# A change to a kernel

A Trainium2 kernel in raw Bass. Each change is traced through the code before it is run; then its result is given, and at the end why.

## The inputs

From the reference program:

~~~python
kernel_name = 'mk_sandwich_d1_jaxref_r8_2bfc5d'
~~~

The reference program's inputs, by name, type and shape:

~~~text
L0_attn_x: float32 [8, 512, 128]
L0_attn_wq: float32 [1, 128, 128]
L0_attn_wk: float32 [1, 128, 128]
L0_attn_wv: float32 [1, 128, 128]
L0_attn_wo: float32 [1, 128, 128]
L0_ffn_g1: float32 [128]
L0_ffn_g2: float32 [128]
L0_ffn_w_down: float32 [128, 64]
L0_ffn_wq: float32 [64, 64]
L0_ffn_wk: float32 [64, 64]
L0_ffn_wv: float32 [64, 64]
L0_ffn_w_up: float32 [64, 128]
L0_ffn_router_w: float32 [128, 8]
L0_ffn_w1: float32 [8, 128, 256]
L0_ffn_w2: float32 [8, 256, 128]
L0_ffn_w3: float32 [8, 128, 256]
~~~

## The kernel

This version passes the check below. Parts that the changes do not touch are left out, as marked.

~~~python
from contextlib import ExitStack
import concourse.bass as bass
from concourse import mybir
F32 = mybir.dt.float32
U32 = mybir.dt.uint32
BF16 = mybir.dt.bfloat16
ACT = mybir.ActivationFunctionType
ALU = mybir.AluOpType
AX = mybir.AxisListType.X
P = 128
NB = 8
T = 512
NT = T // P
D = 128
L = 64
H = 16
HD = L // H
R = 4
G = H // R
SLOTS = 8
NE = 8
F = 256
FH = F // P
EPS = 1e-5
SCALE_A = 1.0 / D
SCALE_B = HD ** -0.5
A_BLOCKS = (((0, 0), (1, 0), (2, 0), (3, 0)), ((1, 1), (2, 1), (3, 1), (3, 3)), ((2, 2), (3, 2)))
PV_STEPS = ("m_pv0", "m_pv1", "f_pv2", "f_pv3")
O_STEPS = ("m_o0", "f_o1", "f_o2", "f_o3")
MAX_JOBS = [(3, r, 1) for r in range(R)] + [(2, r, 1) for r in range(R)] + [(1, 0, 2), (1, 2, 2), (0, 0, R)]
PT_AT = {0: 0, 1: 512, 3: 896}
EXPS = R + 1
ORDER = {
# ... lines 34 to 59 left out
FILL_ORDER = {
# ... lines 61 to 72 left out
SECOND_ORDER = {
# ... lines 74 to 88 left out
LEAD_ORDER = {
# ... lines 90 to 111 left out
TRAIL_ORDER = {
# ... lines 113 to 136 left out
DRAIN_ORDER = {
# ... lines 138 to 157 left out
LAST_ORDER = {
# ... lines 159 to 175 left out
LISTS = {"a": FILL_ORDER, "ap": SECOND_ORDER, "apm": LEAD_ORDER, "pmf": TRAIL_ORDER, "mf": DRAIN_ORDER, "f": LAST_ORDER}
def steps(stages, engine):
    return [s for s in LISTS.get(stages, ORDER)[engine].split() if s[0] in stages or s[:4] in ("warm", "tile", "plan", "paus")]
def is_max(job):
    return job[1:3] == "_x"
def max_name(g, n):
    return f"m_x{g}_{n}" if g else f"p_x{n}"
def jobs(stages):
    return [s for s in steps(stages, "PE") if "_e" not in s and s[:4] not in ("warm", "tile", "plan")]
NTOK = NB * T
TOP = 2
ROW = D + 2
REGION = NTOK + P
TILES = (TOP * NTOK + NE * (P - 1)) // P
SPARE = TILES - TOP * NTOK // P
FULL = NTOK // P
BUFS = 8
E_CREDIT = BUFS
SOON = 4
EARLY = SOON * NE - (NE - 1)
LATE = TILES - EARLY
POWS = 5
PADS_AT = 21
GROUPS = {0: EARLY, EARLY: 24, EARLY + 24: LATE - 24}
EARLY_PAD, LATE_PAD = -(-EARLY // 4) * 4, -(-LATE // 4) * 4
DIFF_AT, SEL_AT, PLACE_AT, ROUTE_OPS = 12, 13, 21, 23
PAUSE, PAUSES = 400, 6
CREDIT = 1
N_FIRST, N_SECOND, N_CONSTS, N_WEIGHTS, N_FILLS = 4, 6, 13, 2 + NE, 6
ROUND = float(1 << 23)
FINAL_AT = [41 + 5 * b for b in range(NB - 1)]
LOAD_AT, SUM_AT, STATS_AT, MEAN_AT, POW_AT, CENTRE_AT, OUT_AT, STORE_AT = 3, 1, 2, 3, 3, 4, 9, 20
def tiles_before_end_of(b):
    return EARLY + NE if b < SOON - 1 else NE * (b + 1) + NE - 1
def due(n, lag):
    b = (n - lag - FINAL_AT[0]) // 5
    return b if 0 <= b < NB - 1 and FINAL_AT[b] + lag == n else None
def left(lag):
    return [b for b in range(NB) if b == NB - 1 or FINAL_AT[b] + lag > TILES]
KZ_WORDS = 2 * G * R * T // 2
KZ_FIRST = KZ_WORDS // 4
class Tile:
    def __init__(self, u, c):
        self.u, self.c, self.n = u, c, BUFS * u + c
        self.buf, self.half, self.turn = c % BUFS, c % 2, u + c // BUFS
    def __add__(self, d):
        return Tile(self.u, self.c + d)
    def exists(self):
        return not isinstance(self.n, int) or 0 <= self.n < TILES
def tile_step(k, body, begin=lambda first, count: None):
    if k in GROUPS:
        begin(k, GROUPS[k])
    body(Tile(0, k - 2))
class Batch:
    def __init__(self, n, parity):
        self.n, self.parity, self.now = n, parity, n + 1
class Rings:
    def __init__(self, full, free, order, before):
        self.full, self.free, self.before = full, free, before
        self.order = ([j for j in order if is_max(j)], [j for j in order if not is_max(j)])
    def index(self, job):
        ring = not is_max(job)
        return self.order[ring].index(job) + self.before[ring][1]
    def bank(self, job):
        return self.index(job) % 2 + (0 if is_max(job) else 2)
    def turns(self, job):
        return self.index(job) // 2
    def count(self, job):
        return self.turns_before(self.bank(job)) + self.turns(job) + 1
    def turns_before(self, bank):
        return self.before[bank // 2][0]
def wait(eng, sem, value):
    if not (isinstance(value, int) and value <= 0):
        eng.wait_ge(sem, value)
def program(nc, x, wq_a, wk_a, wv_a, wo_a, g1, g2, w_down, wq_b, wk_b, wv_b, w_up, router_w,
            w1, w2, w3, cos_a, sin_a, cos_b, sin_b, ident_f, future, future_t, first_slot, region_at,
            full_tiles, tile_numbers, up_to, result_at, before, padding, out):
    with ExitStack() as ctx:
        def sb(name, shape, dt=F32):
            return ctx.enter_context(nc.sbuf_tensor(name, shape, dt))
        def ps(name, shape, dt=F32):
            return ctx.enter_context(nc.psum_tensor(name, shape, dt))
        def sem(name):
            return ctx.enter_context(nc.semaphore(name))
# ... lines 260 to 313 left out
        k_rows = sb("k_rows", [P, NT, H, SLOTS, HD], BF16)
# ... lines 315 to 320 left out
        pT = sb("pT", [P, 2, EXPS, 2 * T])
# ... lines 322 to 347 left out
        place_f = sb("place_f", [P, TOP, NT])
        place_u = sb("place_u", [P, TOP, NT], U32)
        def carve(tensor, shapes):
            views, at = [], 0
            for shape in shapes:
                size, names = 1, " ".join(f"d{n}" for n in range(len(shape)))
                for n in shape:
                    size *= n
                view = tensor[:, at:at + size]
                views.append(view.rearrange(f"p ({names}) -> p {names}",
                                            **{f"d{n}": v for n, v in enumerate(shape)}))
                at += -(-size // 4) * 4
            return views
        kz_words = kz[:, :, :, :, :].rearrange("p a g r t -> p a (g r t)").bitcast(F32)
        [w13] = carve(kz_words[:, 0, :], [[NE, 2 * F]])
        [w2_sb] = carve(a_p[:, :, :].rearrange("p t k -> p (t k)"), [[NE, FH, D]])
        x_rows, x_T, gate_col, pad_f, pad_uf, read_early, read_late = carve(
            a_qkv[:, :, :].rearrange("p t d -> p (t d)"),
            [[BUFS, ROW], [2, D], [BUFS], [NE], [NE], [2, EARLY_PAD], [2, LATE_PAD]])
        silu, hid, hid_T = carve(a_work[:, :, :].rearrange("p n w -> p (n w)"), [[2, F]] * 3)
        [y_rows] = carve(k_rows[:, :, :, :, :].rearrange("p t h s d -> p (t h s d)").bitcast(F32), [[BUFS, D]])
        [le] = carve(a_qT[:, :], [[NB, NE, NE]])
        up_to_sb, tiles_up, bound, lens, sums_at, ends, from_end, at_end = carve(
            a_kT[:, :], [[NE, NE], [(NB + 1) * NE], [(NB + 1) * NE], [NB * NE], [NB], [NB * NE + 1], [NB * NE + 2],
                         [NB * NE + 1]])
        change, parts_of, sums, tile_row, tile_at, tile_soon, whole, taken, within, shares = carve(
            a_xT[:, :], [[2, NB * NE + 1], [2, NB * NE + 1], [2], [1], [2], [2], [NE], [NE], [SOON * NE + 1],
                         [SOON * NE]])
        yin = [half.rearrange("p (n t d) -> p n t d", n=TOP, t=NT)
               for flat, count in ((kz_words[:, 1, :], 4),
                                   (q_rows[:, :, :, :, :, :].rearrange("p a t h s d -> p (a t h s d)").bitcast(F32), 2),
                                   (qT1[:, :, :, :].rearrange("p a g t -> p (a g t)").bitcast(F32), 2))
               for half in (flat[:, n * TOP * NT * D:(n + 1) * TOP * NT * D] for n in range(count))]
        pad_u, soon_u, early_u, late_u = (v.bitcast(U32) for v in (pad_uf, tile_soon, read_early, read_late))
        masks_in = pT[:, 0, 0, 0:3 * P].rearrange("p (n k) -> p n k", n=3)
        future_in, future_t_in, before_in = (masks_in[:, n, :] for n in range(3))
        dest = sb("dest", [P, BUFS], U32)
        pause = sb("pause", [P, PAUSE])
        token_rows = nc.dram_tensor("token_rows", (NE * REGION + SPARE * P, ROW), F32).ap()
        tile_table = nc.dram_tensor("tile_table", (2, EARLY), U32).ap()
        result_rows = nc.dram_tensor("result_rows", (TOP * NTOK + (NE + SPARE) * P, D), F32).ap()
        small = ps("small", [P, 4, T])
        wide = ps("wide", [P, 2, 2 * T])
        small_full = [sem(f"small_full{i}") for i in range(4)]
        small_free = [sem(f"small_free{i}") for i in range(4)]
        wide_full = [sem(f"wide_full{i}") for i in range(2)]
        wide_free = [sem(f"wide_free{i}") for i in range(2)]
        first_in = sem("first_in")
        second_in = sem("second_in")
        masks_done = sem("masks_done")
        consts_in = sem("consts_in")
        weights_in = sem("weights_in")
# ... lines 400 to 408 left out
                 "sq_done", "m_ms", "m_rs", "m_t"]
        names += ["q_" + n for n in ("rope1", "rope", "part1", "rest1", "part2", "rest2", "part3")]
        S = {n: sem("s_" + n) for n in names}
        kz_in = sem("kz_in")
        route = sem("route")
        sent = sem("sent")
        paused = sem("paused")
        tables_done = sem("tables_done")
        tiles_placed = sem("tiles_placed")
        tiles_read = sem("tiles_read")
        pads_done = sem("pads_done")
        spare_in = sem("spare_in")
        tables_in = sem("tables_in")
        pad_in = sem("pad_in")
        x_in = [sem(f"x_in{i}") for i in range(BUFS)]
        y_out = [sem(f"y_out{i}") for i in range(BUFS)]
        xT_full, xT_free, h_full, e_silu, hid_done, hT_full, hT_free, y_full, y_free, dest_done = (
            sem("e_" + n) for n in ("xT_full", "xT_free", "h_full", "silu", "hid_done", "hT_full", "hT_free",
                                    "y_full", "y_free", "dest_done"))
        yin_in = [sem(f"yin_in{i}") for i in range(NB)]
        pair_sum = sem("pair_sum")
        y_sum = sem("y_sum")
        soon_placed = sem("soon_placed")
        soon_out = sem("soon_out")
        soon_in = sem("soon_in")
        rows_at = sem("rows_at")
        cut = sem("cut")
        inv_done = sem("inv_done")
        filled = sem("filled")
        ones_set = sem("ones_set")
        top_exp = sem("top_exp")
# ... lines 440 to 448 left out
        FIRST = ("a", "ap", "apm", "apmf")
        LOOP = "apmf"
        LAST = ("pmf", "mf", "f")
        LOOPED = (len(FIRST), NB)
        def jobs_before(i):
            before = [j for k in range(i) for j in jobs((*FIRST, *[LOOP] * (NB - len(FIRST)), *LAST)[k])]
            maxima = sum(map(is_max, before))
            return [(n // 2, n % 2) for n in (maxima, len(before) - maxima)]
        def iterations(eng, body):
            def one(stages, i, parity, before):
                batch = {s: Batch(i - n, (parity - n) % 2) if s in stages else None for n, s in enumerate("apmf")}
                body(stages, batch["a"], batch["p"], batch["m"], batch["f"],
                     Rings(small_full, small_free, jobs(stages), before))
# ... lines 462 to 479 left out
        def wide_turns(m, w):
            return m.n * (G * EXPS // 2) + (w // 2 + CREDIT)
        def read_table(eng, table, first, count, top_value):
            return nc.values_load_multi_w_load_instructions(
                table[0:1, first:first + count], (eng.engine,), min_val=0, max_val=top_value,
                skip_runtime_bounds_check_because="the tables are built within these bounds")[1]
        def read_tiles(eng, kind, first, count, top_value):
            table, at = (early_u, first) if first < EARLY else (late_u, first - EARLY)
            return enumerate(read_table(eng, table[:, kind, :], at, count, top_value), first)
        def y_bank(tile):
            return wide[:, 1, T:T + D] if tile.n < EARLY else small[:, 2 + tile.half, 0:D]
        def first(batch):
            return isinstance(batch.n, int) and batch.n == 0
        def in_fill(batch):
            return isinstance(batch.n, int) and batch.n < 2
        def p_in_fill(batch):
            return isinstance(batch.n, int) and batch.n == 0
        def rotate_p(eng, ring, p, kinds, chain):
# ... lines 498 to 505 left out
            pair = lambda b, n: b.rearrange("p (n two) -> p n two", two=2)[:, :, n]
            eng.tensor_tensor(t1, qk, cos, ALU.mult).then_inc(S[chain + "rope1"], 1)
            for n in range(2):
                eng.tensor_tensor(pair(t2, n), pair(qk, 1 - n), pair(sin, n), ALU.mult)\
# ... lines 510 to 525 left out
        def rotate_a(eng, ring, a, kind):
# ... lines 527 to 532 left out
            products, done = S["a_rope1_" + kind], S["a_rope_" + kind]
            eng.tensor_tensor(a_m1[:, :, n, :], x_in_, cos_a_sb[:, :, :], ALU.mult).then_inc(products, 1)
            for half in range(2):
                lo, other = half * D // 2, (1 - half) * D // 2
                eng.tensor_tensor(a_m2[:, :, n, lo:lo + D // 2], x_in_[:, :, other:other + D // 2],
                                  sin_a_sb[:, :, lo:lo + D // 2], ALU.mult).then_inc(products, 1)
            eng.wait_ge(products, 3 * a.now)
            eng.tensor_tensor(a_m1[:, :, n, :], a_m1[:, :, n, :], a_m2[:, :, n, :], ALU.add).then_inc(done, 1)
        def held(eng, sem_, value):
            value = value if isinstance(value, int) else eng.compute_val(value)
            eng.wait_ge(half_done, 1)
            wait(eng, sem_, value)
        @block.sync
        def _(sp):
            def load_x(n, loaded):
                sp.dma_start(x1[:, n, :, :], x[n].rearrange("(t p) d -> p t d", p=P)).then_inc(loaded, 16)
# ... lines 549 to 568 left out
            def body(stages, a, p, m, f, ring):
                for step in steps(stages, "SP"):
                    if step == "p_rows":
                        if first(p):
                            sp.wait_ge(fills, N_FILLS)
                        c = sp.compute_val(ring.count("p_k1"))
                        sp.wait_ge(half_done, 1)
                        sp.wait_ge(small_free[ring.bank("p_k1")], c)
                        for r in range(R):
                            sp.dma_start(kz[32 * r:32 * r + 32, p.parity, :, r, :],
                                         k_all[32 * r:32 * r + 32, :, :]).then_inc(kz_in, 16)
# ... lines 580 to 588 left out
            for kind in range(2):
                sp.dma_start(tile_table[kind].rearrange("(n o) -> n o", o=1), soon_u[0:EARLY, kind:kind + 1])\
                    .then_inc(soon_out, 16)
            sp.wait_ge(soon_out, 16 * 2)
            for kind in range(2):
                sp.dma_start(early_u[0:1, kind, 0:EARLY], tile_table[kind:kind + 1, :]).then_inc(soon_in, 16)
            sp.wait_ge(soon_in, 16 * 2)
            rows = {}
            def load_rows(tile):
                if tile.exists():
                    sp.wait_ge(xT_full, tile.n + (E_CREDIT + 1 - BUFS))
                    sp.wait_ge(dest_done, tile.n + (E_CREDIT + 1 - BUFS))
                    sp.dma_start(x_rows[:, tile.buf, :], token_rows[bass.ds(rows[tile.c], P), :])\
                        .then_inc(x_in[tile.buf], 16)
            def read_rows(first, count):
                rows.update(read_tiles(sp, 0, first, count, NE * REGION + (SPARE - 1) * P))
            def load_results(b, half):
                if half == 0:
                    for i in range(BUFS):
                        sp.wait_ge(y_out[i], 16 * len(range(i, tiles_before_end_of(b), BUFS)))
                part = slice(half * NT // 2, (half + 1) * NT // 2)
                for n in range(TOP):
                    at = n * NTOK + b * T
                    rows_ = result_rows[at:at + T, :].rearrange("(p t) d -> p t d", t=NT)
                    sp.dma_start(yin[b][:, n, part, :], rows_[:, part, :]).then_inc(yin_in[b], 16)
            def store(b, half):
                rows_ = out[b].rearrange("(t p) d -> p t d", p=P)
                part = slice(half * NT // 2, (half + 1) * NT // 2)
                sp.wait_ge(final_out, NT * b + (half + 1) * NT // 2)
                sp.dma_start(rows_[:, part, :], x1[:, b, part, :]).then_inc(out_done, 16)
            def batch_step(n):
                for half in range(2):
                    if due(n, STORE_AT + half) is not None:
                        store(due(n, STORE_AT + half), half)
                    if due(n, LOAD_AT + half) is not None:
                        load_results(due(n, LOAD_AT + half), half)
            def body_of_step(s):
                load_rows(s + 2)
                batch_step(s.n)
            def write_pads():
                sp.wait_ge(pads_done, 1)
                for e, row in enumerate(read_table(sp, pad_u, 0, NE, NE * REGION - P)):
                    sp.dma_start(token_rows[bass.ds(row, P), :], padding[e]).then_inc(pad_in, 16)
            sp.wait_ge(sent, 16 * TOP * NT * SOON)
            for k in range(EARLY):
                if k == PADS_AT:
                    write_pads()
# ... lines 636 to 639 left out
            sp.wait_ge(sent, 16 * TOP * NT * NB)
            for k in range(EARLY, TILES + 3):
                tile_step(k, body_of_step, read_rows)
            loads, stores = (sorted((b, half) for half in range(2) for b in left(lag + half))
# ... lines 644 to 654 left out
        def _(pe):
            def keep_warm(count):
                for _ in range(count):
                    pe.matmul(wide[:, 1, T:2 * T], ones[:, :], ones[:, :].unsqueeze(1).to_broadcast([P, NT, P]),
                              start=True, stop=True)
            def take(ring, job, after=(), alone=False):
                need = {ring.bank(job): ring.turns(job)}
                for j in after:
                    need[ring.bank(j)] = max(need.get(ring.bank(j), 0), ring.turns(j) + 1)
                for bank, turns in need.items():
                    (held if alone else wait)(pe, small_free[bank], ring.turns_before(bank) + turns)
                return small[:, ring.bank(job), :]
            def full(ring, job, last):
                last.then_inc(small_full[ring.bank(job)], 1)
# ... lines 669 to 683 left out
            def exp_job(m, g, s):
                w = g * EXPS + s
                wait(pe, wide_free[w % 2], wide_turns(m, w))
                bank = wide[:, w % 2, :]
                if s < R:
# ... lines 689 to 702 left out
            def transposes(ring, job, source, rows, ident, after=(), alone=False):
                bank = take(ring, job, after, alone)
                for t in range(NT):
                    last = pe.transpose(bank[0:rows, t * P:(t + 1) * P], source(t), ident)
                full(ring, job, last)
# ... lines 708 to 721 left out
            def body(stages, a, p, m, f, ring):
                for step in steps(stages, "PE"):
# ... lines 724 to 793 left out
                    elif step[:3] in ("p_k", "p_q"):
                        pe.wait_ge(S["p_rows" if step[2] == "k" else "p_qrows"], p.now)
                        if step[2] == "q":
                            pe.wait_ge(S["p_rows"], p.now)
# ... lines 798 to 863 left out
            def read_experts(first, count):
                if first == 0:
                    pe.wait_ge(soon_in, 16 * 2)
                    pe.wait_ge(weights_in, 16 * N_WEIGHTS)
                    for w in range(2):
                        pe.wait_ge(wide_free[w], CREDIT + NB * G * EXPS // 2)
                        pe.wait_ge(small_free[w], last_count[w])
                elif first == EARLY:
                    pe.wait_ge(tables_done, 1)
                experts.update(read_tiles(pe, 1, first, count, NE - 1))
            def turn_plan():
                for bank in (2, 3):
                    pe.wait_ge(small_free[bank], last_count[bank])
                pe.wait_ge(tiles_placed, 1)
                for n in range(2):
                    last = pe.transpose(small[0:1, 2, n * P:n * P + LATE], tile_at[0:LATE, n:n + 1], idf[0:LATE, 0:LATE])
                last.then_inc(tiles_read, 1)
            def turn_rows(tile):
                pe.wait_ge(x_in[tile.buf], 16 * (tile.turn + 1))
                pe.wait_ge(xT_free, tile.n + E_CREDIT)
                pe.transpose(wide[:, 0, T:T + P], x_rows[:, tile.buf, 0:D], idf[:, :]).then_inc(xT_full, 1)
            def hidden(tile):
                e = experts[tile.c]
                pe.wait_ge(xT_free, tile.n + (E_CREDIT + 1))
                pe.wait_ge(hid_done, tile.n + (E_CREDIT - 1))
                pe.matmul(wide[:, tile.half, 0:T], x_T[:, tile.half, :], w13[:, e, :],
                          start=True, stop=True).then_inc(h_full, 1)
            def turn_hidden(tile):
                pe.wait_ge(hid_done, tile.n + (E_CREDIT + 1))
                pe.wait_ge(hT_free, tile.n + (E_CREDIT - 1))
                for h in range(FH):
                    last = pe.transpose(small[:, tile.half, h * P:(h + 1) * P], hid[:, tile.half, h * P:(h + 1) * P],
                                        idf[:, :])
                last.then_inc(hT_full, 1)
            def down(tile):
                e = experts[tile.c]
                pe.wait_ge(hT_free, tile.n + (E_CREDIT + 1))
                pe.wait_ge(y_free, tile.n + E_CREDIT - (0 if tile.n < EARLY else 1))
                for h in range(FH):
                    last = pe.matmul(y_bank(tile), hid_T[:, tile.half, h * P:(h + 1) * P],
                                     w2_sb[:, e, h, :], start=(h == 0), stop=(h == FH - 1))
                last.then_inc(y_full, 1)
            def body_of_step(s):
                for part, tile in ((turn_rows, s + 2), (hidden, s + 1), (turn_hidden, s), (down, s + -1)):
                    if tile.exists():
                        part(tile)
# ... lines 910 to 915 left out
        def _(act):
            def evacuate(ring, job, out_, in_=None, scale=1.0):
                b = small[:, ring.bank(job), :]
                act.wait_ge(small_full[ring.bank(job)], ring.count(job))
                act.activation(out_, b if in_ is None else in_(b), ACT.Copy, scale=scale)\
                   .then_inc(small_free[ring.bank(job)], 1)
            def body(stages, a, p, m, f, ring):
                for step in steps(stages, "ACT"):
# ... lines 924 to 966 left out
                    elif step[:6] == "p_slot":
                        n = int(step[-1])
                        q = q_rows[:, p.parity, :, :, :, :].rearrange("p t h s d -> p (t h) s d")
                        act.wait_ge(S[("q" if p_in_fill(p) else "p") + f"_part{n + 1}"], p.now)
                        part, lo, hi = ((part1, 0, 3), (part2, 3, 5), (part3, 5, 6))[n]
                        ins = act.activation(q[:, :, lo:hi, :],
# ... lines 973 to 990 left out
                    elif step == "f_sq":
                        act.wait_ge(small_free[ring.bank("f_up")], ring.count("f_up"))
                        wait(act, sent, 16 * TOP * NT * f.n)
                        for t in range(NT):
                            last = act.activation(m_row[:, 0, t, 0:D], res[:, f.n, t, :], ACT.Square,
# ... lines 996 to 1004 left out
            def rows_turned(tile):
                act.wait_ge(xT_full, tile.n + (E_CREDIT + 1))
                act.wait_ge(h_full, tile.n + (E_CREDIT - 1))
                act.activation(x_T[:, tile.half, :], wide[:, 0, T:T + P], ACT.Copy, scale=g2_sb[:, 0:1])\
                   .then_inc(xT_free, 1)
            def silu_of(tile):
                act.wait_ge(h_full, tile.n + (E_CREDIT + 1))
                act.wait_ge(hid_done, tile.n + (E_CREDIT - 1))
                act.activation(silu[:, tile.half, :], wide[:, tile.half, 0:F], ACT.Silu).then_inc(e_silu, 1)
            def hidden_turned(tile):
                act.wait_ge(hT_full, tile.n + (E_CREDIT + 1))
                act.wait_ge(y_full, tile.n + (E_CREDIT - 1))
                act.activation(hid_T[:, tile.half, :], small[:, tile.half, 0:F], ACT.Copy).then_inc(hT_free, 1)
            def centre(b, t):
                if t == 0:
                    act.wait_ge(final_var, b + 1)
                nmean = (a_nb, p_m2)[b % 2]
                act.activation(yin[b][:, 1, t, :], yin[b][:, 0, t, :], ACT.Identity, bias=nmean[:, t:t + 1])\
                   .then_inc(final_centred, 1)
            def batch_step(n):
                for t in range(NT):
                    if due(n, CENTRE_AT + t) is not None:
                        centre(due(n, CENTRE_AT + t), t)
            def body_of_step(s):
                if (s + 2).exists():
                    rows_turned(s + 2)
                batch_step(s.n)
                for part, tile in ((silu_of, s + 1), (hidden_turned, s)):
                    if tile.exists():
                        part(tile)
# ... lines 1035 to 1047 left out
        def _(pool):
            def rsqrt(out_, in_, need, value, done):
                pool.wait_ge(need, value)
                pool.tensor_tensor(out_, in_, neg_half[:, :], ALU.pow).then_inc(done, 1)
            def clear_keys(lo, hi):
                words = kz[:, :, :, :, :].rearrange("p a g r t -> p (a g r t)").bitcast(F32)
                pool.memset(words[:, lo:hi], 0.0).then_inc(fills, 1)
            def body(stages, a, p, m, f, ring):
                pauses = [0]
                for step in steps(stages, "POOL"):
# ... lines 1058 to 1083 left out
                    elif step == "p_cut":
                        cut_p(pool, p, slice(1, 2) if p_in_fill(p) else slice(0, 2), "p_")
                    elif step == "p_slots":
                        held(pool, S["p_part3"], p.now)
                        q = q_rows[:, p.parity, :, :, :, :].rearrange("p t h s d -> p (t h) s d")
                        k = k_rows[:, :, :, :, :].rearrange("p t h s d -> p (t h) s d")
                        pool.memset(q[:, :, 6, 0:2], 0.0)
                        for b, slots in ((part1, (0, 3, 5)), (part2, (1, 4)), (part3, (2,))):
# ... lines 1092 to 1096 left out
                    elif step[:3] == "f_t":
# ... lines 1098 to 1100 left out
                        pool.tensor_tensor(m_row[:, n, :, 0:D], res[:, f.n, :, :],
                                           m_rs[:, :].unsqueeze(2).to_broadcast([P, NT, D]),
                                           ALU.mult).then_inc(S["m_t"], 1)
                    elif step[:6] == "f_send":
                        n, t = divmod(int(step[-1]), NT)
                        if n + t == 0:
                            held(pool, S["m_t"], TOP * f.now)
                            held(pool, route, ROUTE_OPS * f.n + PLACE_AT)
                        pool.indirect_dma_start(token_rows[:, :],
                                                bass.IndirectOffsetOnAxis(ap=place_u[:, n, t:t + 1], axis=0),
                                                m_row[:, n, t, :], None).then_inc(sent, 16)
                    else:
                        raise ValueError(step)
            def send_result(tile):
                if tile.exists():
                    held(pool, y_free, tile.n + (E_CREDIT + 1))
                    pool.indirect_dma_start(result_rows[:, :],
                                            bass.IndirectOffsetOnAxis(ap=dest[:, tile.buf:tile.buf + 1], axis=0),
                                            y_rows[:, tile.buf, :], None).then_inc(y_out[tile.buf], 16)
            def invert(b):
                ve, rstd = ((a_ve, a_rstd), (p_ve, p_rstd))[b % 2]
                pool.wait_ge(final_var, b + 1)
                if b >= 2:
                    pool.wait_ge(final_out, NT * (b - 1))
                pool.tensor_tensor(rstd[:, :], ve[:, :], neg_half[:, :], ALU.pow).then_inc(final_pow, 1)
            def body_of_step(s):
                send_result(s + -1)
                b = due(s.n, POW_AT)
                if b is not None and b < POWS:
                    invert(b)
            early = iter(range(EARLY))
            for s in (*wide_full, *wide_free):
                pool.sem_inc(s, CREDIT)
            for s in (xT_full, xT_free, h_full, e_silu, hid_done, hT_full, hT_free, y_full, y_free, dest_done):
                pool.sem_inc(s, E_CREDIT)
            pool.memset(neg_half[:, :], -0.5).then_inc(half_done, 1)
            clear_keys(0, KZ_FIRST)
            pool.wait_ge(half_done, 1)
            iterations(pool, body)
            for k in (*early, *range(EARLY, TILES + 3)):
                tile_step(k, body_of_step)
            for b in range(POWS, NB):
                invert(b)
        @block.vector
        def _(dve):
            def empty(ring, job, ins):
                ins.then_inc(small_free[ring.bank(job)], 1)
            def await_job(ring, job):
                dve.wait_ge(small_full[ring.bank(job)], ring.count(job))
                return small[:, ring.bank(job), :]
            def norm_stats(src, st, mv, ve, now, stats, var, vareps):
                for t in range(NT):
                    last = dve.bn_stats(st[:, t, :], src(t))
                last.then_inc(stats, 1)
                held(dve, stats, now)
                for t in range(NT):
                    last = dve.bn_aggr(mv[:, t, :], st[:, t, :])
                last.then_inc(var, 1)
                dve.wait_ge(var, now)
                dve.tensor_scalar(ve[:, :], mv[:, :, 1], EPS, None, ALU.add).then_inc(vareps, 1)
            def normalise(dst, src, mv, rstd, done):
                for t in range(NT):
                    last = dve.tensor_scalar(dst(t), src(t), mv[:, t, 0:1], rstd[:, t:t + 1],
                                             ALU.subtract, ALU.mult)
                last.then_inc(done, 1)
            def max_job(m, ring, g, n):
                job = max_name(g, n)
                tile, r0, heads = MAX_JOBS[n]
                bank = await_job(ring, job)
                ins = dve.tensor_reduce(nmax[:, tile, g * R + r0:g * R + r0 + heads],
                                        bank[:, 0:heads * (tile + 1) * P].rearrange("p (h k) -> p h k", h=heads),
                                        AX, ALU.max, negate=True)
                empty(ring, job, ins)
                if (g, n) == (0, len(MAX_JOBS) - 1):
                    dve.wait_ge(small_free[ring.bank(job)], ring.count(job))
            def masks():
                dve.wait_ge(first_in, 16 * N_FIRST)
                dve.wait_ge(second_in, 16 * N_SECOND)
                dve.tensor_copy(idb[:, :], idf[:, :])
                dve.tensor_copy(before_sb[:, :], before_in)
                dve.tensor_copy(future_sb[:, :, :], future_in.unsqueeze(1).to_broadcast([P, R, P]))
                dve.tensor_copy(future_T[:, :, :], future_t_in.unsqueeze(1).to_broadcast([P, 2, P]))\
                   .then_inc(masks_done, 1)
            def clear():
                dve.memset(ones[:, :], 1.0).then_inc(ones_set, 1)
                dve.memset(k_rows[:, :, :, :, :].rearrange("p t h s d -> p (t h s d)").bitcast(F32), 0.0).then_inc(filled, 1)
                dve.memset(v_pad[:, :, :, :, :].rearrange("p a t h c -> p (a t h c)"), 0.0).then_inc(filled, 1)
                dve.wait_ge(filled, 2)
                dve.memset(k_rows[:, :, :, 6, 0:2].rearrange("p t h c -> p (t h) c"), 1.0).then_inc(fills, 1)
                dve.memset(totals[:, 0, :], 0.0)
                dve.memset(sel_before[:, :, :], 0.0).then_inc(fills, 1)
                dve.memset(v_pad[:, :, :, :, HD].rearrange("p a t h -> p (a t h)"), 1.0).then_inc(fills, 1)
            def place_results():
                for n, t in [(n, t) for n in range(TOP) for t in range(NT)][::-1]:
                    last = dve.tensor_scalar(result_sb[:, n, t:t + 1], result_sb[:, 0, 0:1], float(NT),
                                             float(n * NTOK + t), ALU.mult, ALU.add)
                last.then_inc(rows_at, 1)
            routed = [0]
            def then(f, ins):
                routed[0] += 1
                ins.then_inc(route, 1)
                dve.wait_ge(route, ROUTE_OPS * f.n + routed[0])
            def find_top(f, n, scores, parts=range(5)):
                wide_of = lambda c: top[:, :, c:c + 1].to_broadcast([P, NT, NE])
                ops = (
                    lambda: dve.tensor_reduce(top[:, :, n], scores[:, :, :], AX, ALU.max),
                    lambda: dve.tensor_tensor(e_tmp[:, :, :], scores[:, :, :], wide_of(n), ALU.is_equal),
                    lambda: dve.tensor_tensor(e_tmp[:, :, :], e_tmp[:, :, :], slot_sb[:, :, :], ALU.mult),
                    lambda: dve.tensor_reduce(top[:, :, 2], e_tmp[:, :, :], AX, ALU.max),
                    lambda: dve.tensor_tensor(hot[:, n, :, :], slot_sb[:, :, :], wide_of(2), ALU.is_equal))
                for k in parts:
                    then(f, ops[k]())
            def body(stages, a, p, m, f, ring):
                for step in steps(stages, "DVE"):
# ... lines 1215 to 1274 left out
                    elif step == "p_ms":
                        dve.wait_ge(S["p_rstd"], p.now)
                        dve.tensor_tensor(p_m1[:, :], p_mv[:, :, 1], p_rstd[:, :], ALU.mult).then_inc(S["p_w1"], 1)
                        dve.wait_ge(S["p_w1"], p.now)
                        dve.tensor_tensor(p_m2[:, :], p_m1[:, :], p_rstd[:, :], ALU.mult).then_inc(S["p_w2"], 1)
                        dve.wait_ge(S["p_w2"], p.now)
                        dve.tensor_scalar(p_ms[:, :], p_m2[:, :], EPS, None, ALU.add).then_inc(S["p_ms"], 1)
                    elif step in ("p_k0", "p_k1"):
                        wait(dve, kz_in, 16 * R * p.n)
                        n = int(step[-1])
                        bank = await_job(ring, step).bitcast(BF16)
# ... lines 1286 to 1306 left out
                    elif step in O_STEPS:
                        g = O_STEPS.index(step)
                        bank = await_job(ring, step).rearrange("p (t r c) -> p t r c", t=NT, r=R)
                        dve.reciprocal(inv[:, g % 2, :, :], bank[:, :, :, HD]).then_inc(inv_done, 1)
                        dve.wait_ge(inv_done, G * (m if step[0] == "m" else f).n + g + 1)
                        o = o_tok[:, :, :].rearrange("p t (g r d) -> p t g r d", g=G, r=R)[:, :, g, :, :]
                        empty(ring, step, dve.tensor_tensor(
# ... lines 1314 to 1342 left out
                    elif step == "f_at":
                        wait(dve, sent, 16 * TOP * NT * f.n)
                        if first(f):
                            dve.wait_ge(consts_in, 16 * N_CONSTS)
# ... lines 1347 to 1377 left out
            def table(ins):
                count[0] += 1
                ins.then_inc(table_step, 1)
                dve.wait_ge(table_step, count[0])
            by_batch = lambda v: v.rearrange("p (b e) -> p b e", e=NE)
            def round_up(lo, hi):
                up = tiles_up[:, lo * NE:hi * NE]
                table(dve.tensor_scalar(up, totals[:, lo:hi, :].rearrange("p b e -> p (b e)"), (P - 1) / 2, 1.0 / P,
                                        ALU.add, ALU.mult))
                table(dve.tensor_scalar(up, up, ROUND, None, ALU.add))
                table(dve.tensor_scalar(up, up, ROUND, None, ALU.subtract))
            def limit(lo, hi, by, op):
                table(dve.tensor_tensor(by_batch(bound[:, lo * NE:hi * NE]), by_batch(tiles_up[:, lo * NE:hi * NE]),
                                        by.unsqueeze(1).to_broadcast([P, hi - lo, NE]), op))
            def place_ends(lo, hi):
                n = hi - lo
                table(dve.tensor_tensor(lens[:, lo * NE:hi * NE], bound[:, (lo + 1) * NE:(hi + 1) * NE],
                                        bound[:, lo * NE:hi * NE], ALU.subtract))
                table(dve.tensor_tensor(le[:, lo:hi, :, :],
                                        by_batch(lens[:, lo * NE:hi * NE]).unsqueeze(2).to_broadcast([P, n, NE, NE]),
                                        up_to_sb[:, :, :].unsqueeze(1).to_broadcast([P, n, NE, NE]), ALU.mult))
                at = by_batch(ends[:, 1 + lo * NE:1 + hi * NE])
                dve.tensor_reduce(sums_at[:, lo:hi], by_batch(bound[:, lo * NE:hi * NE]), AX, ALU.add)
                table(dve.tensor_reduce(at, le[:, lo:hi, :, :], AX, ALU.add))
                table(dve.tensor_tensor(at, at, sums_at[:, lo:hi].unsqueeze(2).to_broadcast([P, n, NE]), ALU.add))
# ... lines 1403 to 1416 left out
            def plan(part):
                if part == "plan0":
# ... lines 1419 to 1425 left out
                    dve.memset(from_end[:, 0:1], 0.0)
                    table(dve.tensor_scalar(whole[:, :], totals[:, SOON, :], -(P - 1) / 2, 1.0 / P, ALU.add, ALU.mult))
                    table(dve.tensor_scalar(whole[:, :], whole[:, :], ROUND, None, ALU.add))
                    table(dve.tensor_scalar(whole[:, :], whole[:, :], ROUND, None, ALU.subtract))
                    round_up(0, SOON + 1)
                    limit(0, SOON + 1, whole[:, :], ALU.min)
                elif part == "plan1":
                    place_ends(0, SOON)
                    find_tiles(SOON, 0, soon_u[:, 0:1], soon_u[:, 1:2]).then_inc(soon_placed, 1)
                elif part == "plan2":
                    table(dve.tensor_scalar(within[:, :], ends[:, 0:SOON * NE + 1], float(EARLY), None, ALU.min))
                    table(dve.tensor_tensor(shares[:, :], within[:, 1:SOON * NE + 1], within[:, 0:SOON * NE], ALU.subtract))
                    table(dve.tensor_reduce(taken[:, :], shares[:, :].rearrange("p (b e) -> p e b", e=NE), AX, ALU.add))
                    dve.memset(ends[:, 0:1], float(EARLY))
                elif part == "plan3":
                    round_up(0, NB)
                    limit(0, NB, taken[:, :], ALU.max)
                    place_ends(0, NB - 1)
                elif part == "plan4":
                    table(dve.tensor_tensor(pad_f[:, :], totals[:, NB, :], region_sb[:, 0, :], ALU.add))
                    dve.tensor_copy(pad_u[:, :], pad_f[:, :]).then_inc(pads_done, 1)
                    round_up(NB, NB + 1)
                    limit(NB, NB + 1, taken[:, :], ALU.max)
                elif part == "plan5":
                    place_ends(NB - 1, NB)
                    find_tiles(NB, 1, tile_at[:, 0:1], tile_at[:, 1:2]).then_inc(tiles_placed, 1)
                elif part == "plan6":
                    dve.wait_ge(tiles_read, 1)
                    dve.tensor_copy(late_u[0:1, :, 0:LATE],
                                    small[0:1, 2, 0:2 * P].rearrange("p (n c) -> p n c", n=2)[:, :, 0:LATE])\
                       .then_inc(tables_done, 1)
            def take_dest(tile):
                dve.wait_ge(x_in[tile.buf], 16 * (tile.turn + 1))
                wait(dve, y_out[tile.buf], 16 * tile.turn)
                dve.tensor_copy(gate_col[:, tile.buf:tile.buf + 1], x_rows[:, tile.buf, D + 1:D + 2])
                dve.tensor_copy(dest[:, tile.buf:tile.buf + 1], x_rows[:, tile.buf, D:D + 1]).then_inc(dest_done, 1)
            def gated(tile):
                dve.wait_ge(e_silu, tile.n + (E_CREDIT + 1))
                dve.wait_ge(hT_full, tile.n + (E_CREDIT - 1))
                dve.tensor_tensor(hid[:, tile.half, :], silu[:, tile.half, :], wide[:, tile.half, F:2 * F], ALU.mult)\
                   .then_inc(hid_done, 1)
            def result(tile):
                dve.wait_ge(y_full, tile.n + (E_CREDIT + 1))
                dve.tensor_scalar(y_rows[:, tile.buf, :], y_bank(tile),
                                  gate_col[:, tile.buf:tile.buf + 1], None, ALU.mult).then_inc(y_free, 1)
            stats = ((a_st, a_mv, a_ve, a_rstd, a_nb), (p_st, p_mv, p_ve, p_rstd, p_m2))
            def add_pair(b):
                dve.wait_ge(yin_in[b], 16 * TOP * 2)
                dve.tensor_tensor(yin[b][:, 0, :, :], yin[b][:, 0, :, :], yin[b][:, 1, :, :], ALU.add).then_inc(pair_sum, 1)
            def add_kept(b):
                dve.wait_ge(pair_sum, b + 1)
                dve.tensor_tensor(yin[b][:, 0, :, :], yin[b][:, 0, :, :], res[:, b, :, :], ALU.add).then_inc(y_sum, 1)
            def take_stats(b):
                st = stats[b % 2][0]
                dve.wait_ge(y_sum, b + 1)
                for t in range(NT):
                    last = dve.bn_stats(st[:, t, :], yin[b][:, 0, t, :])
                last.then_inc(final_stats, 1)
            def mean_and_var(b):
                st, mv, ve, _, nmean = stats[b % 2]
                dve.wait_ge(final_stats, b + 1)
                for t in range(NT):
                    last = dve.bn_aggr(mv[:, t, :], st[:, t, :])
                last.then_inc(final_mean, 1)
                dve.wait_ge(final_mean, b + 1)
                dve.tensor_scalar(nmean[:, :], mv[:, :, 0], -1.0, None, ALU.mult)
                dve.tensor_scalar(ve[:, :], mv[:, :, 1], EPS, None, ALU.add).then_inc(final_var, 1)
            def finish(b):
                rstd = stats[b % 2][3]
                dve.wait_ge(final_pow, b + 1)
                for t in range(NT):
                    dve.wait_ge(final_centred, NT * b + t + 1)
                    dve.scalar_tensor_tensor(out=x1[:, b, t, :], in0=yin[b][:, 1, t, :], scalar=rstd[:, t:t + 1],
                                             in1=x1[:, b, t, :], op0=ALU.mult, op1=ALU.add).then_inc(final_out, 1)
            FINAL = ((add_pair, 0), (add_kept, SUM_AT), (take_stats, STATS_AT), (mean_and_var, MEAN_AT), (finish, OUT_AT))
            def batch_step(n):
                for part, lag in FINAL:
                    if due(n, lag) is not None:
                        part(due(n, lag))
            def body_of_step(s):
                if (s + 2).exists():
                    take_dest(s + 2)
                batch_step(s.n)
                for part, tile in ((gated, s + 1), (result, s + -1)):
                    if tile.exists():
                        part(tile)
# ... lines 1512 to 1524 left out
def tables():
    import numpy as np
    def by_tile(a):
        return np.ascontiguousarray(a.reshape(NT, P, -1).transpose(1, 0, 2))
# ... lines 1529 to 1539 left out
    cos_b = np.tile(np.repeat(cos, 2, 1), (1, H))
    sin_b = np.tile(np.stack([-sin, sin], -1).reshape(T, HD), (1, H))
# ... lines 1542 to 1556 left out
INPUTS = ["L0_attn_x", "L0_attn_wq", "L0_attn_wk", "L0_attn_wv", "L0_attn_wo", "L0_ffn_g1", "L0_ffn_g2",
          "L0_ffn_w_down", "L0_ffn_wq", "L0_ffn_wk", "L0_ffn_wv", "L0_ffn_w_up", "L0_ffn_router_w",
          "L0_ffn_w1", "L0_ffn_w2", "L0_ffn_w3"]
def kernel(**inputs):
# ... lines 1561 to 1566 left out
    args = [nc.dram_tensor(n, a.shape, mybir.dt.from_np(a.dtype), kind="ExternalInput").ap()
            for n, a in arrays.items()]
    out = nc.dram_tensor("out", (NB, T, D), F32, kind="ExternalOutput").ap()
# ... lines 1570 to 1573 left out
~~~

## The check

Each version is built for the chip and then run in the instruction-level simulator with its race detector on. The run must end, and the outputs must be finite and agree with the reference within bounds. A version can fail by a data race, a semaphore race, a deadlock, NaN or inf, wrong values, a read of memory that it has not written, or a refusal by the build. The simulator fills memory that was never written with NaN and refuses most reads of bytes that still belong to an earlier tile.

## Change 1, to the kernel above

~~~diff
--- before.py
+++ after.py
@@ -206,7 +206,9 @@
 FINAL_AT = [41 + 5 * b for b in range(NB - 1)]
 LOAD_AT, SUM_AT, STATS_AT, MEAN_AT, POW_AT, CENTRE_AT, OUT_AT, STORE_AT = 3, 1, 2, 3, 3, 4, 9, 20
 def tiles_before_end_of(b):
-    return EARLY + NE if b < SOON - 1 else NE * (b + 1) + NE - 1
+    return 0 if b < 0 else EARLY + NE if b < SOON - 1 else NE * (b + 1) + NE - 1
+def end_of(n):
+    return next(b for b in range(NB) if n < tiles_before_end_of(b))
 def due(n, lag):
     b = (n - lag - FINAL_AT[0]) // 5
     return b if 0 <= b < NB - 1 and FINAL_AT[b] + lag == n else None
@@ -363,9 +365,9 @@
         [w2_sb] = carve(a_p[:, :, :].rearrange("p t k -> p (t k)"), [[NE, FH, D]])
         x_rows, x_T, gate_col, pad_f, pad_uf, read_early, read_late = carve(
             a_qkv[:, :, :].rearrange("p t d -> p (t d)"),
-            [[BUFS, ROW], [2, D], [BUFS], [NE], [NE], [2, EARLY_PAD], [2, LATE_PAD]])
+            [[BUFS, ROW], [2, D], [TILES], [NE], [NE], [2, EARLY_PAD], [2, LATE_PAD]])
         silu, hid, hid_T = carve(a_work[:, :, :].rearrange("p n w -> p (n w)"), [[2, F]] * 3)
-        [y_rows] = carve(k_rows[:, :, :, :, :].rearrange("p t h s d -> p (t h s d)").bitcast(F32), [[BUFS, D]])
+        [y_rows] = carve(pT[:, :, :, :].rearrange("p a s w -> p (a s w)"), [[TILES, D]])
         [le] = carve(a_qT[:, :], [[NB, NE, NE]])
         up_to_sb, tiles_up, bound, lens, sums_at, ends, from_end, at_end = carve(
             a_kT[:, :], [[NE, NE], [(NB + 1) * NE], [(NB + 1) * NE], [NB * NE], [NB], [NB * NE + 1], [NB * NE + 2],
@@ -381,7 +383,7 @@
         pad_u, soon_u, early_u, late_u = (v.bitcast(U32) for v in (pad_uf, tile_soon, read_early, read_late))
         masks_in = pT[:, 0, 0, 0:3 * P].rearrange("p (n k) -> p n k", n=3)
         future_in, future_t_in, before_in = (masks_in[:, n, :] for n in range(3))
-        dest = sb("dest", [P, BUFS], U32)
+        dest = sb("dest", [P, TILES], U32)
         pause = sb("pause", [P, PAUSE])
         token_rows = nc.dram_tensor("token_rows", (NE * REGION + SPARE * P, ROW), F32).ap()
         tile_table = nc.dram_tensor("tile_table", (2, EARLY), U32).ap()
@@ -421,7 +423,7 @@
         tables_in = sem("tables_in")
         pad_in = sem("pad_in")
         x_in = [sem(f"x_in{i}") for i in range(BUFS)]
-        y_out = [sem(f"y_out{i}") for i in range(BUFS)]
+        y_out = [sem(f"y_out{i}") for i in range(NB)]
         xT_full, xT_free, h_full, e_silu, hid_done, hT_full, hT_free, y_full, y_free, dest_done = (
             sem("e_" + n) for n in ("xT_full", "xT_free", "h_full", "silu", "hid_done", "hT_full", "hT_free",
                                     "y_full", "y_free", "dest_done"))
@@ -604,8 +606,8 @@
                 rows.update(read_tiles(sp, 0, first, count, NE * REGION + (SPARE - 1) * P))
             def load_results(b, half):
                 if half == 0:
-                    for i in range(BUFS):
-                        sp.wait_ge(y_out[i], 16 * len(range(i, tiles_before_end_of(b), BUFS)))
+                    for i in range(b + 1):
+                        wait(sp, y_out[i], 16 * len(range(tiles_before_end_of(i - 1), tiles_before_end_of(i))))
                 part = slice(half * NT // 2, (half + 1) * NT // 2)
                 for n in range(TOP):
                     at = n * NTOK + b * T
@@ -1115,8 +1117,8 @@
                 if tile.exists():
                     held(pool, y_free, tile.n + (E_CREDIT + 1))
                     pool.indirect_dma_start(result_rows[:, :],
-                                            bass.IndirectOffsetOnAxis(ap=dest[:, tile.buf:tile.buf + 1], axis=0),
-                                            y_rows[:, tile.buf, :], None).then_inc(y_out[tile.buf], 16)
+                                            bass.IndirectOffsetOnAxis(ap=dest[:, tile.n:tile.n + 1], axis=0),
+                                            y_rows[:, tile.n, :], None).then_inc(y_out[end_of(tile.n)], 16)
             def invert(b):
                 ve, rstd = ((a_ve, a_rstd), (p_ve, p_rstd))[b % 2]
                 pool.wait_ge(final_var, b + 1)
@@ -1456,9 +1458,8 @@
                        .then_inc(tables_done, 1)
             def take_dest(tile):
                 dve.wait_ge(x_in[tile.buf], 16 * (tile.turn + 1))
-                wait(dve, y_out[tile.buf], 16 * tile.turn)
-                dve.tensor_copy(gate_col[:, tile.buf:tile.buf + 1], x_rows[:, tile.buf, D + 1:D + 2])
-                dve.tensor_copy(dest[:, tile.buf:tile.buf + 1], x_rows[:, tile.buf, D:D + 1]).then_inc(dest_done, 1)
+                dve.tensor_copy(gate_col[:, tile.n:tile.n + 1], x_rows[:, tile.buf, D + 1:D + 2])
+                dve.tensor_copy(dest[:, tile.n:tile.n + 1], x_rows[:, tile.buf, D:D + 1]).then_inc(dest_done, 1)
             def gated(tile):
                 dve.wait_ge(e_silu, tile.n + (E_CREDIT + 1))
                 dve.wait_ge(hT_full, tile.n + (E_CREDIT - 1))
@@ -1466,8 +1467,8 @@
                    .then_inc(hid_done, 1)
             def result(tile):
                 dve.wait_ge(y_full, tile.n + (E_CREDIT + 1))
-                dve.tensor_scalar(y_rows[:, tile.buf, :], y_bank(tile),
-                                  gate_col[:, tile.buf:tile.buf + 1], None, ALU.mult).then_inc(y_free, 1)
+                dve.tensor_scalar(y_rows[:, tile.n, :], y_bank(tile),
+                                  gate_col[:, tile.n:tile.n + 1], None, ALU.mult).then_inc(y_free, 1)
             stats = ((a_st, a_mv, a_ve, a_rstd, a_nb), (p_st, p_mv, p_ve, p_rstd, p_m2))
             def add_pair(b):
                 dve.wait_ge(yin_in[b], 16 * TOP * 2)
~~~

### Trace

1. The diff, in order.
   - `tiles_before_end_of` returns 0 for negative b, and `end_of(n)` is new.
   - `gate_col` grows from 8 to 71 words inside `a_qkv`.
   - `y_rows` moves from `k_rows` (8 slots) to `pT` (71 slots).
   - `dest` grows from 8 to 71 words.
   - `y_out` holds NB semaphores, indexed by batch group.
   - `load_results` waits on groups 0..b.
   - `send_result` indexes `dest` and `y_rows` by `tile.n` and increments `y_out[end_of(tile.n)]`.
   - `take_dest` loses `wait(dve, y_out[tile.buf], 16 * tile.turn)` and indexes by `tile.n`.
   - `result` indexes by `tile.n`.

2. Constants. NTOK = 4096, so TILES = (8192 + 1016)//128 = 71, SPARE = 7, EARLY = 32 - 7 = 25 and LATE = 46. EARLY_PAD = 28 and LATE_PAD = 48. Tile steps give u = 0, so `tile.n` is the plain integer c. With `exists()` it lies in 0..70, and every `[:, tile.n:tile.n + 1]` stays inside 71 columns.

3. Groups. `tiles_before_end_of` gives 33, 33, 33, 39, 47, 55, 63, 71 for b = 0..7. `end_of(0)` = 0, `end_of(32)` = 0, `end_of(33)` = 3 because 33 < 33 fails for b = 0, 1, 2, `end_of(39)` = 4 and `end_of(70)` = 7. The `next` never runs out. Group counts are 33, 0, 0, 6, 8, 8, 8, 8, which sum to 71.

4. Can `load_results` wait on too much or too little? For b = 0 it waits for `y_out[0]` >= 528, which is all 33 DMAs. For b = 1 the new value for i = 1 is 16 * len(range(33, 33)) = 0, and `wait` skips it. For b = 3 it adds `y_out[3]` >= 96. For b = 7 it waits for every group. The set of tiles awaited equals the set under the old per-buffer counts.

5. Several DMAs in flight now share one semaphore. The Trainium skill's page on DMA warns that an intermediate threshold can be filled by a later DMA's engine completions. Each printed threshold here is the whole total of its semaphore: 528 of 528, 96 of 96, 128 of 128. No later increment exists that could stand in, so the total means every write has landed. That closes the semaphore question on the SP side.

6. Could the load wait for a tile sent only after it? The first load is at step n = FINAL_AT[0] + 3 = 44 and needs tiles 0..32. Pool sends tile n - 1 at step n, so tile 32 goes at step 33. For b = 3, FINAL_AT = 56, the load is at 59 and tile 38 is sent at 39. The last Pool trip is k = 73, s = 71, which sends tile 70. Loads left over for b = 7 need tile 70, whose row load itself waits `xT_full` and `dest_done`. No cycle appears.

7. `a_qkv` carve. `x_rows` takes 8 * 130 = 1040 words and `x_T` 256, reaching 1296. `gate_col` takes 71 padded to 72, reaching 1368. `pad_f` 8 gives 1376 and `pad_uf` 8 gives 1384. `read_early` 56 gives 1440 and `read_late` 96 gives 1536. The declaration of `a_qkv` is left out. A `p t d` tensor with NT = 4 and three D-wide parts has 4 * 384 = 1536 words, which this would fill exactly. The views stay disjoint, since `carve` advances `at` past each.

8. `pT` carve. `pT` is `[P, 2, EXPS, 2 * T]` in F32, so 2 * 5 * 1024 = 10240 words. 71 * 128 = 9088 fits, and the four-name rearrange matches the four dimensions. `dest` grows by 63 words, 252 bytes per partition. The full SBUF total cannot be formed, and this growth is small.

9. Removed wait. What did `y_out[tile.buf] >= 16 * turn` protect? It kept tile 8's `gate_col`, `dest` and `y_rows` writes behind the DMA that read tile 0's slots. Now tile 0 uses column 0 and tile 8 uses column 8, and `y_rows[:, 8, :]` is words 1024..1151 against 0..127. No slot is reused, so neither the DMA's source nor its offset column is overwritten. `x_rows` reuse does not depend on that wait: `load_rows` waits `xT_full` and `dest_done` at tile.n + 1, less BUFS, beyond the credit.

10. Are the new columns written before they are read? `take_dest(s + 2)` writes `gate_col` and `dest` column n at step n - 2. `result(s - 1)` reads `gate_col` column n three steps later on DVE, after a `gated` instruction and a `y_full` wait. Pool reads `dest` column n after `held(pool, y_free, tile.n + 9)`, whose increment comes from `result(n)`, later than the `dest` copy on the FIFO DVE queue. `y_rows[:, n, :]` is written by that same `result`. The renames agree on both sides.

11. New lifetime: can `result` write `pT` while attention still uses it? ACT's exponentials are the writers. `read_experts` at first == 0 waits both `wide_free` for CREDIT + 8 * 20 / 2 = 81, the full count of exponentials over all batches. Tile 0's `down` comes three steps after that on PE, and `result(0)` waits its `y_full`. The exponential writes are therefore finished.

12. PE's reads of `pT` by the PV steps are the harder side. `f_pv2` and `f_pv3` belong to the last "f" list, into which "tile" steps may also be mixed, and LAST_ORDER, `product_v` and the step dispatch are left out. If the PV matmuls stand before `down(0)` on PE, the skill's statement that matmuls complete in program order makes `y_full` cover them. Tile 0's `result` comes on DVE only at the fourth tile step. The early tiles end at word 3200, inside the first 5120-word half, and the second half is first touched by tile 40. No printed line places a PV step after `down(0)`.

13. Other users of `pT`: `masks_in` is words 0..383, read by `masks()` and signalled with `masks_done` at the start. `yin` uses `kz`, `q_rows` and `qT1`, w13 uses `kz`, and w2 uses `a_p`. None overlaps `pT` in the tail. Leaving `k_rows` removes an alias.

14. Operands. The indirect DMA offset stays a [P, 1] U32 column and its source a dense 128-word SBUF row. The DVE output stays F32 in SBUF. Without the DVE wait more scatters can be outstanding, but each still follows its own `y_free`, and `f_send` already issues 64 scatters without per-DMA waits in its printed branch.

15. Weighing. Counts, groups, bounds and renamed columns agree. The riskiest new access is `result(0)` writing `pT` words 0..127. It is closed against exponentials by the `wide_free` waits in `read_experts`, and against PV reads by `y_full` from a later PE matmul, provided the unseen order has PV first. The forecast is a pass, with the remaining doubt a data race on `pT`.

Verdict before the run: it passes the check (chance of passing: 82 in 100).

### Result

The version passed the check. It also gave the right result on a Trainium2 chip.

## Why change 1 passed

A near version failed with a semaphore race:

~~~text
SemaphoreRace: SP (I-837) waits for semaphore $189 y_out1 >= 80, which can be met by Pool (I-9745) (incremented it to 80) and also by Pool (I-9829) (incremented it to 112): on hardware the wait may pass after either.
~~~

From that version to this one:

~~~diff
--- before.py
+++ after.py
@@ -207,5 +207,7 @@
 LOAD_AT, SUM_AT, STATS_AT, MEAN_AT, POW_AT, CENTRE_AT, OUT_AT, STORE_AT = 3, 1, 2, 3, 3, 4, 9, 20
 def tiles_before_end_of(b):
-    return EARLY + NE if b < SOON - 1 else NE * (b + 1) + NE - 1
+    return 0 if b < 0 else EARLY + NE if b < SOON - 1 else NE * (b + 1) + NE - 1
+def end_of(n):
+    return next(b for b in range(NB) if n < tiles_before_end_of(b))
 def due(n, lag):
     b = (n - lag - FINAL_AT[0]) // 5
@@ -422,5 +424,5 @@
         pad_in = sem("pad_in")
         x_in = [sem(f"x_in{i}") for i in range(BUFS)]
-        y_out = [sem(f"y_out{i}") for i in range(BUFS)]
+        y_out = [sem(f"y_out{i}") for i in range(NB)]
         xT_full, xT_free, h_full, e_silu, hid_done, hT_full, hT_free, y_full, y_free, dest_done = (
             sem("e_" + n) for n in ("xT_full", "xT_free", "h_full", "silu", "hid_done", "hT_full", "hT_free",
@@ -605,6 +607,6 @@
             def load_results(b, half):
                 if half == 0:
-                    for i in range(BUFS):
-                        sp.wait_ge(y_out[i], 16 * len(range(i, tiles_before_end_of(b), BUFS)))
+                    for i in range(b + 1):
+                        wait(sp, y_out[i], 16 * len(range(tiles_before_end_of(i - 1), tiles_before_end_of(i))))
                 part = slice(half * NT // 2, (half + 1) * NT // 2)
                 for n in range(TOP):
@@ -1117,5 +1119,5 @@
                     pool.indirect_dma_start(result_rows[:, :],
                                             bass.IndirectOffsetOnAxis(ap=dest[:, tile.n:tile.n + 1], axis=0),
-                                            y_rows[:, tile.n, :], None).then_inc(y_out[tile.buf], 16)
+                                            y_rows[:, tile.n, :], None).then_inc(y_out[end_of(tile.n)], 16)
             def invert(b):
                 ve, rstd = ((a_ve, a_rstd), (p_ve, p_rstd))[b % 2]
~~~

The easiest place to break is the wait in `load_results`, because the change removes `wait(dve, y_out[tile.buf], 16 * tile.turn)` from `take_dest`. In the kernel before the change that line also serialised each semaphore: tile 41's result, and so its scatter, came only after `y_out[1]` had reached 80. Tiles 1, 9, 17, 25 and 33 had then landed.

The near version kept per-buffer semaphores. For b = 3, `16 * len(range(1, 39, 8))` is 80, an intermediate value. With no wait holding them back, tiles 41 and 49 can be in flight beside tile 33; 112 is the seventh scatter's total, tile 49. The message names y_out1 >= 80, met at 80 or at 112.

The rule is the message's, and the Trainium skill's DMA page gives the hardware reason: engines finish independently, so a later DMA's completions can fill an earlier count. The near version on a chip is not run; a premature load of `result_rows` is the likely harm.

Here `.then_inc(y_out[end_of(tile.n)], 16)` makes each threshold the semaphore's final total: 528 for group 0, 96 for group 3, 128 for groups 4 to 7. Groups 1 and 2 are empty and `wait` skips them. Nothing later can stand in. The removed wait's other task, protecting reused slots, ends because `dest`, `gate_col` and `y_rows` have 71 separate slots.

The trace in hindsight. The forecast was right. Step 5 decided it, with step 3's groups (33, 0, 0, 6, 8, 8, 8, 8) and step 9's removed slot reuse. Step 9 listed slot protection only; the removed wait also kept scatters on one semaphore in sequence, which is why the near version failed. Steps 11 and 12 rested on left-out lines: the increments of `wide_free`, `product_v` and LAST_ORDER. The checker's pass settles the doubt about a race on `pT` in the simulated program, and the declaration of `a_qkv` evidently holds 1536 words. The chip run gave the right result.

To carry over. When a change removes a wait that kept DMAs on one semaphore in sequence, recheck every other wait on that semaphore: an intermediate threshold does not prove that the earlier DMAs have landed when an increment it does not count is ordered neither after the wait nor after the increments it counts, while the semaphore's full final total does.
